# Transformer layer: causal attention and top-two expert feed-forward on 4096 tokens

A Trainium2 kernel in raw Bass, and a series of changes to it. Each change is traced through the code, then its result is given.

The kernel runs in stages: it normalizes and transposes the tokens, forms queries, keys, values and routing, runs the experts, attends, and projects the result. In `stage_attend` a loop over 16 heads walks 36 units of `QUADS`; PE computes scores from bf16 pieces into `psS`, ScalarE applies `Exp` into `probs`, and PE accumulates four 32-row groups of products in `psO`. ScalarE copies `psO` to `oT`, `turn` sums the four groups into `psN` through a matmul with `sel`, and `normalize` on DVE divides by the denominators and writes `attn`. During the same head, DVE and PE find the score maxima of the next head and pass them through `psMT`, a bf16 view of other columns of `psN`. Within a stage, order between engines comes from counted semaphores, most of which `start_counts` raises to `START`.

## The inputs

The reference program's inputs, by name, type and shape:

~~~text
L0_attn_hidden_states: float32 [1, 4096, 256]
L0_attn_c_attn_w: float32 [256, 768]
L0_attn_c_attn_b: float32 [768]
L0_attn_c_proj_w: float32 [256, 256]
L0_attn_c_proj_b: float32 [256]
L0_ffn_router_w: float32 [8, 256]
L0_ffn_w1: float32 [8, 256, 1024]
L0_ffn_w2: float32 [8, 1024, 256]
~~~

## The kernel

This version passes the check below. Parts that the changes do not touch are left out, as marked.

~~~python
import numpy as np
import concourse.bass as bass
from concourse import mybir
P = 128
F32 = mybir.dt.float32
BF16 = mybir.dt.bfloat16
I32 = mybir.dt.int32
ALU = mybir.AluOpType
ACT = mybir.ActivationFunctionType
AX = mybir.AxisListType.X
S, D, H, HD = 4096, 256, 16, 16
E, F, CAP = 8, 1024, 1280
TOPK = 2
NT = S // P
CH = 512
NCH = S // CH
KD = D // P
KF = F // P
VW = HD + 1
NB = 72
JG = 20
NEG = -1.0e37
FAR = float(1 << 20)
EPS = 1e-5
SPLIT = 3
PAIRS = 6
AUG = PAIRS * HD + SPLIT
QUADS = [(qt, b) for qt in range(NCH - 1, -1, -1) for b in range(qt + 1)]
NQ = len(QUADS)
TILES = [(i, c) for c in range(NCH - 1, -1, -1) for i in range(4 * c, NT)]
NTL = len(TILES)
FIRST_EARLY = min(t for t, (i, c) in enumerate(TILES) if c < 2)
START = 1
CREDIT = 2
RING = 3
def const_layout():
    at, cols = {}, 0
    for name, width in (("ident", P), ("tri", P), ("sel", VW), ("mult", 3 * NT), ("eid", E), ("grid", JG),
                        ("block", NB), ("tok", NT), ("scan", TOPK * E * NT), ("maskT", 4 * P), ("maskS", P)):
        at[name] = (cols, width)
        cols += width
    return at, cols
def const_array():
    at, cols = const_layout()
    c = np.zeros((P, cols), np.float32)
    def put(name, value):
        a, w = at[name]
        c[:, a:a + w] = np.broadcast_to(value, (P, w))
    r = np.arange(P)
    put("ident", np.eye(P))
    put("tri", r[:, None] < r[None, :])
    sel = np.zeros((P, VW))
    for g in range(4):
        sel[32 * g + np.arange(VW), np.arange(VW)] = 1.0
    put("sel", sel)
    first, second = S // 3, 2 * S // 3
    pos = r[:, None] + P * np.arange(NT)[None, :]
    regions = [pos < first, (pos >= first) & (pos < second), pos >= second]
    put("mult", np.concatenate([np.float32(1.0) + np.float32(0.6) * g.astype(np.float32) for g in regions], 1))
    put("eid", np.arange(E) - E)
    put("grid", P * np.arange(JG))
    put("block", np.arange(NB))
    put("tok", pos)
    put("scan", (np.arange(TOPK * E * NT) % NT != 0))
    put("maskT", np.where(r[:, None] > np.arange(-3 * P, P)[None, :], NEG, 0.0))
    put("maskS", np.where(r[None, :] > r[:, None], NEG, 0.0))
    return c
def build(nc, x, w_attn, b_attn, b_qk, w_proj, b_proj, w_router, w1, w2, consts, out):
    at, CW = const_layout()
    from contextlib import ExitStack
    ctx = ExitStack()
    with ctx:
        def sb(name, shape, dt=F32, scope=ctx):
            return scope.enter_context(nc.sbuf_tensor(name, shape, dt))
        fresh = []
        def sem(name):
            fresh.append(ctx.enter_context(nc.semaphore(name)))
            return fresh[-1]
        def start_counts(pool):
            for s in fresh:
                pool.sem_inc(s, START)
            fresh.clear()
        def pool_dma_sems(name, n=2):
            return [ctx.enter_context(nc.semaphore(f"{name}{j}")) for j in range(n)]
        def sems(name, n=2):
            return [sem(f"{name}{j}") for j in range(n)]
        x_rows = x.rearrange("a s d -> (a s) d")
        out_rows = out.rearrange("a s d -> (a s) d")
        xn_dram = nc.dram_tensor("xn_scratch", [S, D], F32, kind="Internal").ap()
        qk_dram = nc.dram_tensor("qk_scratch", [2, SPLIT, D, S], BF16, kind="Internal").ap()
        list_dram = nc.dram_tensor("list_scratch", [NB * P, 1], F32, kind="Internal").ap()
        y_dram = nc.dram_tensor("y_scratch", [NB * P, D], F32, kind="Internal").ap()
        cst = sb("cst", [P, CW])
        def con(name):
            a, w = at[name]
            return cst[:, a:a + w]
# ... lines 97 to 116 left out
        def wait_apart(eng, name, semaphore, value):
            eng.wait_ge(semaphore, value)
            eng.sem_inc(passed[name], 1)
# ... lines 120 to 135 left out
        def stage_tokens():
            scope = ExitStack()
            with scope:
# ... lines 139 to 142 left out
                psT = [scope.enter_context(nc.psum_tensor(f"psT{j}", [P, KD, CH], F32)) for j in range(2)]
                psV = scope.enter_context(nc.psum_tensor("psV", [P, 4, CH], F32))
# ... lines 145 to 154 left out
                def _(sp):
                    sp.dma_start(cst[:], consts).then_inc(s_const, 16)
                    sp.dma_start(wv[:, :, 0:D], w_attn[:, 2 * D:3 * D].rearrange("(k p) n -> p k n", p=P)).then_inc(s_const, 16)
                    sp.dma_start(wv[:, :, D:D + E], w_router.rearrange("(k p) e -> p k e", p=P)).then_inc(s_const, 16)
                    sp.dma_start(bv[:], b_attn[:, 2 * D:3 * D].to_broadcast([P, D])).then_inc(s_const, 16)
                    with sp.Fori(0, NCH // 2) as i:
                        for j in (0, 1):
                            sp.wait_ge(xn_ready[j], START + 4 * i)
                            sp.dma_start(x_st[j], x_blocks[bass.ds(2 * i + j, 1)].rearrange("c p b d -> (c p) b d")).then_inc(x_loaded[j], 16)
                            sp.dma_start(w1_sb[:, :, bass.ds(2 * i + j, 1), :].rearrange("p k e f -> p (k e) f"),
                                         w1_dram[bass.ds(2 * i + j, 1)].rearrange("e p k f -> (e p) k f")).then_inc(w1_loaded, 16)
                    sp.dma_start(wqk[:], w_attn[:, 0:2 * D].rearrange("(k p) n -> p k n", p=P)).then_inc(s_const, 16)
                    sp.dma_start(bqk[:], b_qk).then_inc(s_const, 16)
                    sp.dma_start(wp[:], w_proj.rearrange("(k p) n -> p k n", p=P)).then_inc(s_const, 16)
                    sp.dma_start(bp[:], b_proj.to_broadcast([P, D])).then_inc(s_const, 16)
                @block.gpsimd
                def _(pool):
                    start_counts(pool)
                    pool.memset(ones[:], 1.0).then_inc(s_pool0, 1)
                    pool.memset(eps[:], EPS).then_inc(s_pool0, 1)
                    pool.memset(v_all[:, :, :, HD:VW], 1.0).then_inc(s_pool0, 1)
                    with pool.Fori(0, NCH // 2) as i:
                        for j in (0, 1):
                            pool.wait_ge(xT_ready[j], START + 2 * i + 2)
                            pool.tensor_copy(xT_all[:, bass.ds(2 * i + j, 1), :].rearrange("p c x -> p (c x)"),
                                             xT_st[j].rearrange("p k s -> p (k s)")).then_inc(xT_kept[j], 1)
                def chunks(eng, first, both, last):
                    first()
                    with eng.Fori(0, NCH // 2 - 1) as i:
                        both(2 * i, i, 0)
                        both(2 * i + 1, i, 1)
                    both(NCH - 2, NCH // 2 - 1, 0)
                    last(NCH - 1, NCH // 2 - 1, 1)
                @block.vector
                def _(dve):
                    dve.wait_ge(s_const, START + 64)
                    dve.tensor_copy(identb[:], ident).then_inc(s_vec0, 1)
                    dve.tensor_copy(maskT[:], con("maskT")).then_inc(s_vec0, 1)
                    dve.tensor_copy(maskS[:], con("maskS")).then_inc(s_vec0, 1)
                    def normalize(n, i, j):
                        dve.wait_ge(x_loaded[j], START + 16 * i + 16)
                        for b in range(4):
                            dve.bn_stats(stats[j][:, b, :], x_st[j][:, b, :]).then_inc(st_ready, 1)
                        wait_apart(dve, "dve", st_ready, START + 4 * n + 4)
                        for b in range(4):
                            dve.bn_aggr(mv[j][:, b, :], stats[j][:, b, :]).then_inc(mv_ready[j], 1)
                        dve.wait_ge(std_ready[j], START + i + 1)
                        dve.reciprocal(rstd[j][:], std[j][:]).then_inc(rstd_ready, 1)
                        dve.wait_ge(rstd_ready, START + n + 1)
                        dve.wait_ge(xT_in_psum[j], START + i)
                        dve.wait_ge(xn_stored[j], START + 16 * i)
                        for b in range(4):
                            dve.tensor_scalar(xn_st[j][:, b, :], x_st[j][:, b, :], mv[j][:, b, 0:1],
                                              rstd[j][:, b:b + 1], ALU.subtract, ALU.mult).then_inc(xn_ready[j], 1)
                    def keep_turned(n, i, j):
                        dve.wait_ge(xT_in_psum[j], START + i + 1)
                        dve.wait_ge(xT_kept[j], START + i)
                        dve.wait_ge(v_in_psum, START + 2 * i)
                        dve.tensor_copy(xT_st[j][:, 1, :], psT[j][:, 1, :]).then_inc(xT_ready[j], 1)
                    def keep_values(n, i, j):
                        dve.wait_ge(v_in_psum, START + n + 1)
                        for b in range(4):
                            dve.tensor_tensor(v_all[:, :, bass.ds(4 * n + b, 1), 0:HD].rearrange("p h b d -> p h (b d)"),
                                              psV[:, b, 0:D].rearrange("p (h d) -> p h d", h=H),
                                              bv[:].rearrange("p (h d) -> p h d", h=H), ALU.add)
                        dve.tensor_copy(logits[:, bass.ds(4 * n, 4), :], psV[:, :, D:D + E]).then_inc(v_out, 1)
                    def both(n, i, j):
                        keep_turned(n, i, j)
                        normalize(n + 1, i + j, 1 - j)
                        keep_values(n, i, j)
                    def last(n, i, j):
                        keep_turned(n, i, j)
                        keep_values(n, i, j)
                    chunks(dve, lambda: normalize(0, 0, 0), both, last)
                @block.scalar
                def _(act):
                    act.wait_ge(s_pool0, START + 3)
                    def normalize(n, i, j):
                        act.wait_ge(mv_ready[j], START + 4 * i + 4)
                        act.wait_ge(rstd_ready, START + 2 * i)
                        act.activation(std[j][:], mv[j][:, :, 1], ACT.Sqrt, bias=eps[:, 0:1], scale=1.0).then_inc(std_ready[j], 1)
                        act.wait_ge(xn_ready[j], START + 4 * i + 4)
                        act.dma_start(xn_blocks[bass.ds(n, 1)].rearrange("c p b d -> (c p) b d"), xn_st[j]).then_inc(xn_stored[j], 16)
                    def keep_turned(n, i, j):
                        act.wait_ge(xT_in_psum[j], START + i + 1)
                        act.wait_ge(xT_kept[j], START + i)
                        act.wait_ge(v_in_psum, START + 2 * i)
                        act.copy(xT_st[j][:, 0, :], psT[j][:, 0, :]).then_inc(xT_ready[j], 1)
                    def both(n, i, j):
                        keep_turned(n, i, j)
                        normalize(n + 1, i + j, 1 - j)
                    chunks(act, lambda: normalize(0, 0, 0), both, keep_turned)
                    for j in (0, 1):
                        act.wait_ge(xn_stored[j], START + 16 * (NCH // 2))
                @block.tensor
                def _(pe):
                    pe.wait_ge(s_const, START + 64)
                    def turn(n, i, j):
                        pe.wait_ge(xn_ready[j], START + 4 * i + 4)
                        pe.wait_ge(xT_ready[j], START + 2 * i)
                        for k in range(KD):
                            for b in range(4):
                                ins = pe.transpose(psT[j][:, k, b * P:(b + 1) * P], xn_st[j][:, b, k * P:(k + 1) * P], ident)
                        ins.then_inc(xT_in_psum[j], 1)
                    def values(n, i, j):
                        pe.wait_ge(xT_ready[j], START + 2 * i + 2)
                        pe.wait_ge(v_out, START + n)
                        for b in range(4):
                            for k in range(KD):
                                ins = pe.matmul(psV[:, b, 0:D + E], xT_st[j][:, k, b * P:(b + 1) * P], wv[:, k, :],
                                                start=(k == 0), stop=(k == KD - 1))
                        ins.then_inc(v_in_psum, 1)
                    def both(n, i, j):
                        values(n, i, j)
                        turn(n + 1, i + j, 1 - j)
                    chunks(pe, lambda: turn(0, 0, 0), both, values)
        def stage_queries():
            scope = ExitStack()
            with scope:
# ... lines 274 to 298 left out
                psQ = [scope.enter_context(nc.psum_tensor(f"psQ{q}", [P, CH], F32)) for q in range(2)]
                psR = [scope.enter_context(nc.psum_tensor(f"psR{q}", [P, TOPK, NT, E], F32)) for q in range(2)]
# ... lines 301 to 303 left out
                ONEHOT_LINKS = 11
# ... lines 305 to 310 left out
                def _(sp):
# ... lines 312 to 315 left out
                    with sp.Fori(0, NCH // 2) as m:
# ... lines 317 to 321 left out
                        sp.dma_start(w2_sb[:, bass.ds(E // 2 + m, 1)].rearrange("p e k d -> p (e k) d"),
                                     w2_dram[bass.ds(E // 2 + m, 1)].rearrange("e p k d -> (e p) k d")).then_inc(w2_loaded, 16)
                    for q in range(2):
                        sp.wait_ge(q_stored[q], START + 16 * 2 * NCH)
                @block.gpsimd
                def _(pool):
# ... lines 328 to 331 left out
                    def scatter(i, first=False):
                        for k in range(TOPK):
                            if not first:
                                pool.wait_ge(listed[k], 16 * i)
                            pool.tensor_copy(sidx[k][:], slot_out[:, k, bass.ds(i, 1)]).then_inc(idx_ready, 1)
                            pool.tensor_copy(stok[k][:], con("tok")[:, bass.ds(i, 1)]).then_inc(idx_ready, 1)
                            wait_apart(pool, "pool", idx_ready, START + 4 * i + 2 * k + 2)
                            pool.indirect_dma_start(out=list_dram, out_offset=bass.IndirectOffsetOnAxis(ap=sidx[k][:, 0:1], axis=0),
# ... lines 340 to 364 left out
                def _(dve):
                    n = [0]
                    def link(ins):
                        n[0] += 1
                        ins.then_inc(route, 1)
                        dve.wait_ge(route, START + n[0])
                    def wide(a, shape):
                        return a.to_broadcast(shape)
                    eid = con("eid")
                    SH = [P, NT, E]
# ... lines 375 to 438 left out
                def _(pe):
                    pe.wait_ge(s_const, START + 128)
                    def count():
                        pe.wait_ge(route, START + ONEHOT_LINKS)
                        rows = onehot[:].rearrange("p k b e -> p (k b e)")
                        pe.matmul(psR[0][:].rearrange("p k b e -> p (k b e)"), con("tri"), rows, start=True, stop=True).then_inc(counted, 1)
                        pe.matmul(psR[1][:].rearrange("p k b e -> p (k b e)"), ones[:], rows, start=True, stop=True).then_inc(counted, 1)
                    count()
                    with pe.Fori(0, NCH) as i:
# ... lines 448 to 453 left out
        def stage_experts():
            scope = ExitStack()
            with scope:
# ... lines 457 to 464 left out
                psX = scope.enter_context(nc.psum_tensor("psX", [P, CH], F32))
                psH = scope.enter_context(nc.psum_tensor("psH", [P, F], F32))
                psHT = scope.enter_context(nc.psum_tensor("psHT", [P, KF, P], F32))
                psY = [scope.enter_context(nc.psum_tensor(f"psY{j}", [P, CH], F32)) for j in range(2)]
# ... lines 469 to 474 left out
                NI = NB // 2
                @block.sync
                def _(sp):
                    sp.dma_start(listed_rows[:], list_dram.rearrange("(b p) o -> b (p o)", p=P)).then_inc(list_loaded, 16)
                    with sp.Fori(0, NI) as i:
                        for j in (0, 1):
                            sp.wait_ge(y_ready, START + 2 * i + j + 1)
                            sp.dma_start(y_dram[bass.ds((2 * i + j) * P, P), :], y_sb[j][:]).then_inc(y_stored[j], 16)
                    for j in (0, 1):
                        sp.wait_ge(y_stored[j], START + 16 * NI)
                @block.gpsimd
                def _(pool):
                    start_counts(pool)
                    pool.wait_ge(tokens_ready, START + 1)
                    def gather(i, first=False):
                        for j in (0, 1):
                            if not first:
                                pool.wait_ge(x_turned, START + 2 * i - 1 + j)
                                pool.wait_ge(gathered[j], 16 * i)
                            pool.tensor_copy(gidx[j][:], tokens[:, bass.ds(2 * i + j, 1)]).then_inc(gidx_ready[j], 1)
                            wait_apart(pool, "pool", gidx_ready[j], START + i + 1)
                            pool.indirect_dma_start(out=xg[j][:], out_offset=None, in_=xn_dram,
# ... lines 497 to 505 left out
                    def x_copy(n, j):
                        dve.wait_ge(x_turned, START + n + 1)
                        dve.tensor_copy(xgT[j][:], psX[:, 0:D].rearrange("p (k t) -> p k t", k=KD)).then_inc(xgT_ready, 1)
# ... lines 509 to 521 left out
                    def gelu(n):
                        act.wait_ge(h_in_psum, START + n + 1)
                        act.wait_ge(h_turned, START + n)
                        act.activation(h_sb[:], psH[:], ACT.Gelu).then_inc(h_ready, 1)
                    def y_copy(n, i, j):
                        act.wait_ge(y_in_psum, START + n + 1)
                        act.wait_ge(y_stored[j], START + 16 * i)
                        act.copy(y_sb[j][:], psY[j][:, 0:D]).then_inc(y_ready, 1)
# ... lines 530 to 538 left out
                def _(pe):
                    pe.wait_ge(list_loaded, START + 16)
                    pe.transpose(psX[:, 0:NB], listed_rows[:], ident[0:NB, 0:NB]).then_inc(list_turned, 1)
                    pe.wait_ge(tokens_ready, START + 1)
                    def turn_x(n, i, j):
                        pe.wait_ge(gathered[j], 16 * i + 16)
                        pe.wait_ge(xgT_ready, START + n)
                        for k in range(KD):
                            ins = pe.transpose(psX[:, k * P:(k + 1) * P], xg[j][:, k * P:(k + 1) * P], ident)
                        ins.then_inc(x_turned, 1)
# ... lines 549 to 558 left out
                    def turn_h(n):
                        pe.wait_ge(h_ready, START + n + 1)
                        pe.wait_ge(hT_ready, START + n)
                        for k in range(KF):
                            ins = pe.transpose(psHT[:, k, :], h_sb[:, k * P:(k + 1) * P], ident)
                        ins.then_inc(h_turned, 1)
                    def second(n, i, j):
# ... lines 566 to 571 left out
                        for k in range(KF):
                            ins = pe.matmul(psY[j][:, 0:D], hT[:, k, :],
                                            w2_sb[:, bass.ds(expert, 1), k, :].rearrange("p e d -> p (e d)"),
                                            start=(k == 0), stop=(k == KF - 1))
                        ins.then_inc(y_in_psum, 1)
                    turn_x(0, 0, 0)
                    pe.wait_ge(w1_loaded, START + 16 * E)
                    first(0, 0)
                    turn_x(1, 0, 1)
                    pe.wait_ge(w2_loaded, START + 16 * E)
                    with pe.Fori(0, NI - 1) as i:
                        for j in (0, 1):
                            turn_h(2 * i + j)
                            first(2 * i + j + 1, 1 - j)
                            second(2 * i + j, i, j)
                            turn_x(2 * i + j + 2, i + 1, j)
                    turn_h(NB - 2)
                    first(NB - 1, 1)
                    second(NB - 2, NI - 1, 0)
                    turn_h(NB - 1)
                    second(NB - 1, NI - 1, 1)
        def stage_attend(attn, side):
            scope = ExitStack()
            with scope:
                qa = [sb(f"qa{j}", [AUG, S], BF16, scope=scope) for j in range(2)]
                ka = [sb(f"ka{j}", [AUG, S], BF16, scope=scope) for j in range(2)]
                vh = [sb(f"vh{j}", [P, NT, 32], scope=scope) for j in range(2)]
                probs = [sb(f"probs{j}", [P, 4, CH], scope=scope) for j in range(2)]
                oT = [sb(f"oT{j}", [P, CH], scope=scope) for j in range(2)]
                rden = sb("rden", [P, 4, 1], scope=scope)
                mxp = sb("mxp", [P, NT, NCH], scope=scope)
                nm = sb("nm", [P, NT], scope=scope)
                nr = sb("nr", [P, NT], scope=scope)
                nm3 = sb("nm3", [P, SPLIT, NT], BF16, scope=scope)
                mT = sb("mT", [SPLIT * NT, P], BF16, scope=scope)
                psS = scope.enter_context(nc.psum_tensor("psS", [P, RING, CH], F32))
                psM = scope.enter_context(nc.psum_tensor("psM", [P, RING, CH], F32))
                psO = scope.enter_context(nc.psum_tensor("psO", [P, CH], F32))
                psN = scope.enter_context(nc.psum_tensor("psN", [P, CH], F32))
                psMT = psN[:].bitcast(BF16)[0:SPLIT * NT, CH:CH + P]
                aug_ones, pads = sem("aug_ones"), sem("pads")
                late_loaded, early_loaded = sems("late_loaded"), sems("early_loaded")
                v_ready = sem("v_ready")
                s_ready, exp_done, pv_done = sem("s_ready"), sem("exp_done"), sem("pv_done")
                o_copied, o_turned, normed, recip = sem("o_copied"), sem("o_turned"), sem("normed"), sem("recip")
                m_ready, m_done, m_chain = sem("m_ready"), sem("m_done"), sem("m_chain")
                negm_ready, negm_turned, negm_copied, negm_loaded = (
                    sem("negm_ready"), sem("negm_turned"), sem("negm_copied"), sem("negm_loaded"))
                yg = [sb(f"yg{k}", [P, D], scope=scope) for k in range(TOPK)]
                xr = sb("xr", [P, D], scope=scope)
                yidx = [sb(f"yidx{k}", [P, 1], I32, scope=scope) for k in range(TOPK)]
                ygate = [sb(f"ygate{k}", [P, 1], scope=scope) for k in range(TOPK)]
                (y_here, xr_here), side_step = pool_dma_sems("side_rows"), sem("side_step")
                SIDE_STEPS = 9
                M_LINKS = 6
                NI = H // 2 - 1
                LATE, EARLY = 3 * 6 * 16, 6 * 16
                block = scope.enter_context(nc.Block())
                def heads(eng, step):
                    with eng.Fori(0, NI) as i:
                        step(2 * i, 0, 2 * i + 1, i)
                        step(2 * i + 1, 1, 2 * i + 2, i)
                    step(H - 2, 0, H - 1, NI)
                    step(H - 1, 1, None, NI)
                def tiles_of(u):
                    n = NQ - 3
                    return range(NTL * min(u, n) // n, NTL * min(u + 1, n) // n)
                def ends_tile(u):
                    return u == NQ - 1 or QUADS[u + 1][0] != QUADS[u][0]
                def places(u):
                    qt, b = QUADS[u]
                    if b < qt or qt == 0:
                        return [(g, 0, CH) for g in range(4)]
                    return [(0, 0, CH), (1, 0, 3 * P), (2, 0, 2 * P), (2, 2 * P, P)]
                widths = [[sum(w for n, _, w in places(u) if n == m) for m in range(places(u)[3][0] + 1)] for u in range(NQ)]
                first_unit = [sum(len(w) for w in widths[:u]) for u in range(NQ + 1)]
                NU = first_unit[NQ]
                def before(n):
                    return n - RING if n >= RING else max(m for m in range(NU) if m % RING == n) - NU
                @block.sync
                def _(sp):
                    def load(g, j, step):
# ... lines 654 to 657 left out
                        for which in range(SPLIT):
                            n = SPLIT - which
                            sp.dma_start(qa[j][r:r + n * HD, cols], qk_dram[0, 0:n, f, cols]).then_inc(loaded[j], 16)
                            sp.dma_start(ka[j][r:r + n * HD, cols],
                                         qk_dram[1, which:which + 1, f, cols].to_broadcast([n, HD, 2 * CH])).then_inc(loaded[j], 16)
                            r += n * HD
                    def negm(g, j):
                        sp.wait_ge(negm_copied, START + g + 1)
                        for c in range(SPLIT):
                            sp.dma_start(qa[j][PAIRS * HD + c:PAIRS * HD + c + 1, :].rearrange("c (b q) -> c b q", q=P),
                                         mT[c * NT:(c + 1) * NT, :]).then_inc(negm_loaded, 16)
# ... lines 669 to 682 left out
                def _(pool):
                    start_counts(pool)
                    for j in (0, 1):
                        pool.memset(ka[j][PAIRS * HD:AUG, :], 1.0).then_inc(aug_ones, 1)
                    pool.wait_ge(aug_ones, START + 2)
                    for j in (0, 1):
                        pool.memset(vh[j][:, :, VW:32], 0.0).then_inc(pads, 1)
                    pool.wait_ge(pads, START + 2)
                    for g in (0, 1):
                        pool.tensor_copy(vh[g][:, :, 0:VW], v_all[:, g]).then_inc(v_ready, 1)
                    def side_sum(n):
                        at_step = [0]
                        def after(ins, k=1):
                            ins.then_inc(side_step, 1)
                            at_step[0] += 1
                            wait_apart(pool, "pool", side_step, START + SIDE_STEPS * n + at_step[0])
                        cols = bass.ds(n, 1)
                        pool.dma_start(xr[:], x_rows[bass.ds(n * P, P), :]).then_inc(xr_here, 16)
                        for k in range(TOPK):
                            after(pool.tensor_copy(yidx[k][:], slot_in[:, k, cols]))
# ... lines 703 to 714 left out
                    def step(h, j, g, i):
                        side_sum(2 * h)
                        side_sum(2 * h + 1)
                        if g is not None and not isinstance(g, int):
                            pool.wait_ge(pv_done, START + NQ * h + NQ + CREDIT)
                            pool.tensor_copy(vh[j][:, :, 0:VW], v_all[:, bass.ds(h + 2, 1)].rearrange("p h b d -> p (h b) d")).then_inc(v_ready, 1)
                    heads(pool, step)
                @block.vector
                def _(dve):
# ... lines 724 to 726 left out
                    def tile(g, t):
                        i, c = TILES[t]
                        w = min(CH, (i + 1) * P - c * CH)
                        dve.wait_ge(m_ready, START + NTL * g + t + 1)
                        dve.tensor_reduce(mxp[:, i, c:c + 1], psM[:, t % RING, 0:w], AX, ALU.max).then_inc(m_done, 1)
                    def finish(g):
                        n = [0]
                        def link(ins):
                            n[0] += 1
                            ins.then_inc(m_chain, 1)
                            dve.wait_ge(m_chain, START + M_LINKS * g + n[0] + 1)
                        dve.wait_ge(m_done, START + NTL * g + NTL + RING)
                        link(dve.tensor_reduce(nm[:], mxp[:], AX, ALU.max))
                        link(dve.tensor_scalar(nm[:], nm[:], -1.0, None, ALU.mult))
                        dve.wait_ge(negm_turned, START + g)
                        link(dve.tensor_copy(nm3[:, 0, :], nm[:]))
                        link(dve.tensor_tensor(nr[:], nm[:], nm3[:, 0, :], ALU.subtract))
                        link(dve.tensor_copy(nm3[:, 1, :], nr[:]))
                        link(dve.tensor_tensor(nm3[:, 2, :], nr[:], nm3[:, 1, :], ALU.subtract))
                        assert n[0] == M_LINKS
                    def keep_negm(g):
                        dve.wait_ge(negm_turned, START + g + 1)
                        dve.wait_ge(negm_loaded, START + 16 * SPLIT * g)
                        dve.tensor_copy(mT[:], psMT).then_inc(negm_copied, 1)
                    def normalize(h, qt, q):
                        dve.wait_ge(o_turned, START + q + 1 + CREDIT)
                        o = psN[:, 0:P].rearrange("p (b d) -> p b d", b=4)
                        dve.reciprocal(rden[:], o[:, :, HD:VW]).then_inc(recip, 1)
                        dve.wait_ge(recip, START + q + 1)
                        dve.tensor_tensor(attn[:, 4 * qt:4 * qt + 4, bass.ds(h * HD, HD)], o[:, :, 0:HD],
                                          rden[:].to_broadcast([P, 4, HD]), ALU.mult).then_inc(normed, 1)
                    for t in range(NTL):
                        tile(0, t)
                    finish(0)
                    keep_negm(0)
                    def step(h, j, g, i):
                        for u in range(NQ + 2):
                            if g is not None and u < NQ:
                                for t in tiles_of(u):
                                    tile(g, t)
                                if u == NQ - 4:
                                    finish(g)
                                if u == NQ - 1:
                                    keep_negm(g)
                            if u >= 2 and ends_tile(u - 2):
                                qt = QUADS[u - 2][0]
                                normalize(h, qt, NCH * h + NCH - 1 - qt)
                    heads(dve, step)
                @block.scalar
                def _(act):
                    act.sem_inc(exp_done, RING)
                    def exps(h, u):
                        for m, w in enumerate(widths[u]):
                            n = first_unit[u] + m
                            act.wait_ge(s_ready, START + NU * h + n + 1)
                            if m == 0:
                                act.wait_ge(pv_done, START + NQ * h + u + 1)
                            act.activation(probs[u % 2][:, m, 0:w], psS[:, n % RING, 0:w], ACT.Exp).then_inc(exp_done, 1)
                    def o_copy(h, u):
                        q = NCH * h + NCH - 1 - QUADS[u][0]
                        act.wait_ge(pv_done, START + NQ * h + u + 1 + CREDIT)
                        act.wait_ge(o_turned, START + q + 1)
                        act.copy(oT[(NCH - 1 - QUADS[u][0]) % 2][:], psO[:]).then_inc(o_copied, 1)
                    def step(h, j, g, i):
                        for u in range(NQ):
                            exps(h, u)
                            if u >= 1 and ends_tile(u - 1):
                                o_copy(h, u - 1)
                        o_copy(h, NQ - 1)
                    heads(act, step)
                @block.tensor
                def _(pe):
# ... lines 799 to 802 left out
                    def tile(g, jg, t):
                        i, c = TILES[t]
                        w = min(CH, (i + 1) * P - c * CH)
                        diagonal = c == i // 4
                        pe.wait_ge(m_done, START + NTL * g + t + 1)
                        ins = pe.matmul(psM[:, t % RING, 0:w], qa[jg][0:PAIRS * HD, i * P:(i + 1) * P], ka[jg][0:PAIRS * HD, c * CH:c * CH + w],
                                        start=True, stop=not diagonal)
                        if diagonal:
                            ins = pe.matmul(psM[:, t % RING, w - P:w], identb[:], maskS[:], start=False, stop=True)
                        ins.then_inc(m_ready, 1)
                    def scores(h, j, u, g):
                        qt, b = QUADS[u]
                        m, col, w = places(u)[g]
                        n = first_unit[u] + m
                        kb = 4 * b + g
                        if col == 0:
                            pe.wait_ge(exp_done, START + NU * h + before(n) + 1 + RING)
                        out_at = psS[:, n % RING, :]
                        ins = pe.matmul(out_at[:, col:col + w], ka[j][:, kb * P:(kb + 1) * P],
                                        qa[j][:, (qt + 1) * CH - w:(qt + 1) * CH], start=True, stop=b < qt)
                        if b == qt:
                            m = P if w < CH or g == 0 else (g + 1) * P
                            ins = pe.matmul(out_at[:, col:col + m], identb[:], maskT[:, 4 * P - m:4 * P], start=False, stop=True)
                        if col + w == widths[u][places(u)[g][0]]:
                            ins.then_inc(s_ready, 1)
                    def products(h, j, u):
                        qt, b = QUADS[u]
                        pe.wait_ge(exp_done, START + NU * h + first_unit[u + 1] + RING)
                        if b == 0:
                            pe.wait_ge(o_copied, START + NCH * h + NCH - 1 - qt)
                        for g in range(4):
                            m, col, w = places(u)[g]
                            ins = pe.matmul(psO[32 * g:32 * g + 32, CH - w:CH], vh[j][:, 4 * b + g, :],
                                            probs[u % 2][:, m, col:col + w], start=(b == 0), stop=(b == qt),
                                            tile_position=(0, 32 * g))
                        ins.then_inc(pv_done, 1)
                    def turn(h, u, g):
                        qt = QUADS[u][0]
                        q = NCH * h + NCH - 1 - qt
                        pe.wait_ge(o_copied, START + q + 1)
                        pe.wait_ge(normed, START + q)
                        if g is not None:
                            pe.wait_ge(negm_copied, START + g + 1)
                        for b in range(4):
                            ins = pe.matmul(psN[:, 32 * b:32 * b + VW], oT[(NCH - 1 - qt) % 2][:, b * P:(b + 1) * P], con("sel"),
                                            start=True, stop=True)
                        ins.then_inc(o_turned, 1)
                    def turn_negm(g, n):
                        pe.wait_ge(m_chain, START + M_LINKS * g + M_LINKS + 1)
                        pe.wait_ge(normed, START + n)
                        pe.transpose(psMT, nm3[:].rearrange("p c b -> p (c b)"), identb[:]).then_inc(negm_turned, 1)
                    pe.wait_ge(late_loaded[0], START + LATE)
                    pe.wait_ge(early_loaded[0], START + EARLY)
                    for t in range(NTL):
                        tile(0, 0, t)
                    turn_negm(0, 0)
                    def step(h, j, g, i):
                        done = 0
                        for u in range(NQ + 2):
                            tiles = list(tiles_of(u)) if g is not None and u < NQ else []
                            for n in range(4):
                                for t in tiles[n * len(tiles) // 4:(n + 1) * len(tiles) // 4]:
                                    if t == 0:
                                        pe.wait_ge(late_loaded[1 - j], START + LATE * (i + 1 + j))
                                    if t == FIRST_EARLY:
                                        pe.wait_ge(early_loaded[1 - j], START + EARLY * (i + 1 + j))
                                    tile(g, 1 - j, t)
                                if u == 0 and n == 0:
                                    pe.wait_ge(negm_loaded, START + 16 * SPLIT * (h + 1))
                                    pe.wait_ge(v_ready, START + h + 1)
                                if u < NQ:
                                    scores(h, j, u, n)
                            if 1 <= u <= NQ:
                                products(h, j, u - 1)
                            if g is not None and u == NQ - 1:
                                turn_negm(g, NCH * h + done)
                            if u >= 2 and ends_tile(u - 2):
                                turn(h, u - 2, g if u > NQ - 1 else None)
                                done += 1
                    heads(pe, step)
        def stage_output(attn, side):
            scope = ExitStack()
            with scope:
# ... lines 886 to 888 left out
                psA = [scope.enter_context(nc.psum_tensor(f"psA{j}", [P, CH], F32)) for j in range(2)]
                psP = [scope.enter_context(nc.psum_tensor(f"psP{j}", [P, CH], F32)) for j in range(2)]
# ... lines 891 to 894 left out
                NI = NT // 2
                @block.sync
                def _(sp):
                    with sp.Fori(0, NI) as i:
                        for j in (0, 1):
                            sp.wait_ge(res_ready[j], START + i + 1)
                            sp.dma_start(out_rows[bass.ds((2 * i + j) * P, P), :], res[j][:]).then_inc(res_stored[j], 16)
                    for j in (0, 1):
                        sp.wait_ge(res_stored[j], START + 16 * NI)
                @block.gpsimd
                def _(pool):
                    start_counts(pool)
                    with pool.Fori(0, NI) as i:
                        for j in (0, 1):
                            pool.wait_ge(a_turned[j], START + i)
                            pool.tensor_copy(at_st[j][:], attn[:, bass.ds(2 * i + j, 1), :].rearrange("p b d -> p (b d)")).then_inc(staged[j], 1)
                @block.scalar
                def _(act):
                    with act.Fori(0, NI) as i:
                        for j in (0, 1):
                            act.wait_ge(a_turned[j], START + i + 1)
                            act.wait_ge(projected[j], START + i)
                            act.copy(aT[j][:], psA[j][:, 0:D].rearrange("p (k t) -> p k t", k=KD)).then_inc(aT_ready[j], 1)
                @block.vector
                def _(dve):
                    with dve.Fori(0, NI) as i:
                        for j in (0, 1):
                            dve.wait_ge(projected[j], START + i + 1)
                            dve.wait_ge(res_stored[j], START + 16 * i)
                            dve.tensor_tensor(res[j][:], psP[j][:, 0:D], side[:, bass.ds(2 * i + j, 1), :].rearrange("p b d -> p (b d)"),
                                              ALU.add).then_inc(res_ready[j], 1)
                @block.tensor
                def _(pe):
                    def turn(i, j):
                        pe.wait_ge(staged[j], START + i + 1)
                        pe.wait_ge(aT_ready[j], START + i)
                        for k in range(KD):
                            ins = pe.transpose(psA[j][:, k * P:(k + 1) * P], at_st[j][:, k * P:(k + 1) * P], ident)
                        ins.then_inc(a_turned[j], 1)
                    def project(i, j):
                        pe.wait_ge(aT_ready[j], START + i + 1)
                        pe.wait_ge(res_ready[j], START + i)
                        for k in range(KD):
                            ins = pe.matmul(psP[j][:, 0:D], aT[j][:, k, :], wp[:, k, :], start=(k == 0), stop=(k == KD - 1))
                        ins.then_inc(projected[j], 1)
# ... lines 940 to 955 left out
def kernel(L0_attn_hidden_states, L0_attn_c_attn_w, L0_attn_c_attn_b, L0_attn_c_proj_w, L0_attn_c_proj_b,
# ... lines 957 to 966 left out
    args = [nc.dram_tensor(n, a.shape, mybir.dt.from_np(a.dtype), kind="ExternalInput").ap() for n, a in arrays.items()]
    out = nc.dram_tensor("out", (1, S, D), F32, kind="ExternalOutput").ap()
# ... lines 969 to 972 left out
~~~

## The check

Each version is built for the chip and then run in the instruction-level simulator with its race detector on. The run must end, and the outputs must be finite and agree with the reference within bounds. A version can fail by a data race (a PSUM bank conflict among them), a semaphore race, a deadlock, NaN or inf, wrong values, a read of memory that it has not written, or a refusal by the build. The simulator fills memory that was never written with NaN and refuses most reads of bytes that still belong to an earlier tile.

## Change 1, to the kernel above

~~~diff
--- before.py
+++ after.py
@@ -35,7 +35,7 @@
 RING = 3
 def const_layout():
     at, cols = {}, 0
-    for name, width in (("ident", P), ("tri", P), ("sel", VW), ("mult", 3 * NT), ("eid", E), ("grid", JG),
+    for name, width in (("ident", P), ("tri", P), ("mult", 3 * NT), ("eid", E), ("grid", JG),
                         ("block", NB), ("tok", NT), ("scan", TOPK * E * NT), ("maskT", 4 * P), ("maskS", P)):
         at[name] = (cols, width)
         cols += width
@@ -49,10 +49,6 @@
     r = np.arange(P)
     put("ident", np.eye(P))
     put("tri", r[:, None] < r[None, :])
-    sel = np.zeros((P, VW))
-    for g in range(4):
-        sel[32 * g + np.arange(VW), np.arange(VW)] = 1.0
-    put("sel", sel)
     first, second = S // 3, 2 * S // 3
     pos = r[:, None] + P * np.arange(NT)[None, :]
     regions = [pos < first, (pos >= first) & (pos < second), pos >= second]
@@ -598,6 +594,7 @@
                 vh = [sb(f"vh{j}", [P, NT, 32], scope=scope) for j in range(2)]
                 probs = [sb(f"probs{j}", [P, 4, CH], scope=scope) for j in range(2)]
                 oT = [sb(f"oT{j}", [P, CH], scope=scope) for j in range(2)]
+                osum = sb("osum", [P, 4, VW], scope=scope)
                 rden = sb("rden", [P, 4, 1], scope=scope)
                 mxp = sb("mxp", [P, NT, NCH], scope=scope)
                 nm = sb("nm", [P, NT], scope=scope)
@@ -613,7 +610,7 @@
                 late_loaded, early_loaded = sems("late_loaded"), sems("early_loaded")
                 v_ready = sem("v_ready")
                 s_ready, exp_done, pv_done = sem("s_ready"), sem("exp_done"), sem("pv_done")
-                o_copied, o_turned, normed, recip = sem("o_copied"), sem("o_turned"), sem("normed"), sem("recip")
+                o_copied, o_turned, o_summed, recip = sem("o_copied"), sem("o_turned"), sem("o_summed"), sem("recip")
                 m_ready, m_done, m_chain = sem("m_ready"), sem("m_done"), sem("m_chain")
                 negm_ready, negm_turned, negm_copied, negm_loaded = (
                     sem("negm_ready"), sem("negm_turned"), sem("negm_copied"), sem("negm_loaded"))
@@ -750,11 +747,13 @@
                         dve.tensor_copy(mT[:], psMT).then_inc(negm_copied, 1)
                     def normalize(h, qt, q):
                         dve.wait_ge(o_turned, START + q + 1 + CREDIT)
-                        o = psN[:, 0:P].rearrange("p (b d) -> p b d", b=4)
-                        dve.reciprocal(rden[:], o[:, :, HD:VW]).then_inc(recip, 1)
+                        groups = psN[:].rearrange("p (b g d) -> p b d g", b=4, g=4)
+                        dve.tensor_reduce(osum[:], groups[:, :, 0:VW, :], AX, ALU.add).then_inc(o_summed, 1)
+                        dve.wait_ge(o_summed, START + q + 1)
+                        dve.reciprocal(rden[:], osum[:, :, HD:VW]).then_inc(recip, 1)
                         dve.wait_ge(recip, START + q + 1)
-                        dve.tensor_tensor(attn[:, 4 * qt:4 * qt + 4, bass.ds(h * HD, HD)], o[:, :, 0:HD],
-                                          rden[:].to_broadcast([P, 4, HD]), ALU.mult).then_inc(normed, 1)
+                        dve.tensor_tensor(attn[:, 4 * qt:4 * qt + 4, bass.ds(h * HD, HD)], osum[:, :, 0:HD],
+                                          rden[:].to_broadcast([P, 4, HD]), ALU.mult)
                     for t in range(NTL):
                         tile(0, t)
                     finish(0)
@@ -840,16 +839,15 @@
                         qt = QUADS[u][0]
                         q = NCH * h + NCH - 1 - qt
                         pe.wait_ge(o_copied, START + q + 1)
-                        pe.wait_ge(normed, START + q)
+                        pe.wait_ge(o_summed, START + q)
                         if g is not None:
                             pe.wait_ge(negm_copied, START + g + 1)
                         for b in range(4):
-                            ins = pe.matmul(psN[:, 32 * b:32 * b + VW], oT[(NCH - 1 - qt) % 2][:, b * P:(b + 1) * P], con("sel"),
-                                            start=True, stop=True)
+                            ins = pe.transpose(psN[:, b * P:(b + 1) * P], oT[(NCH - 1 - qt) % 2][:, b * P:(b + 1) * P], ident)
                         ins.then_inc(o_turned, 1)
                     def turn_negm(g, n):
                         pe.wait_ge(m_chain, START + M_LINKS * g + M_LINKS + 1)
-                        pe.wait_ge(normed, START + n)
+                        pe.wait_ge(o_summed, START + n)
                         pe.transpose(psMT, nm3[:].rearrange("p c b -> p (c b)"), identb[:]).then_inc(negm_turned, 1)
                     pe.wait_ge(late_loaded[0], START + LATE)
                     pe.wait_ge(early_loaded[0], START + EARLY)
~~~

Four transposes of oT into psN and a DVE tensor_reduce into osum replace the sel matmul, and o_summed takes the place of normed. Two things are to be checked: whether each tensor_tensor in normalize has finished reading osum and rden before the next call rewrites them, and whether the transposes, now filling all of psN, stay ordered against writes and reads of psMT.

`normalize` now issues three DVE instructions: `tensor_reduce` writes `osum`, `reciprocal` writes `rden`, and `tensor_tensor` reads both and increments nothing. `QUADS` ends with qt = 1 in units 33 and 34 and qt = 0 in unit 35, so `step` calls `normalize` at u = 36 and u = 37, where `u < NQ` admits no tile between them. The second `tensor_reduce` waits only on `o_turned`. PE raised it after `o_summed` at START + q, reached by the first reduce; DVE's own `recip` wait reaches the first `reciprocal`. The `tensor_tensor` after it is covered by neither.

The Trainium skill's VectorE page calls the DRAIN between ops a start-to-start gap and not a data-visibility fence. So `osum` is rewritten unordered with its reader; `rden` is rewritten only later, after the new sum.

`psMT` covers fp32 columns 256 to 319 of `psN`. `turn_negm` waits for `o_summed` at START + 8h + 6, and the turns at u = 36 and 37 wait for `negm_copied`. That order stands; the race on `osum` remains.

Verdict: it fails with a data race.

Result: the version failed with a data race.

~~~text
RaceCondition: Single-core race (core 0)
WRITE(osum) without proper synchronization with prior op READ(osum) which is DVE instruction #772, but this WRITE is only synchronized with DVE instructions through #771.
Prior Instruction I-3725 : DVE TensorTensor out=[dt.float32@attn_set:R[DVE_tmp_3730][[8192, 128], [256, 4], [1, 16]]] in=[dt.float32@osum_set:[[68, 128], [17, 4], [1, 16]], dt.float32@rden_set:[[4, 128], [1, 4], [0, 16]]] op=AluOpType.mult 
Current Instruction I-3735 : DVE TensorReduce wait:S[o_turned]>=R[DVE_tmp_3732] out=[dt.float32@osum_set:[[68, 128], [1, 68]]] in=[dt.float32@psN_set:[[512, 128], [128, 4], [1, 17], [32, 4]]] op=AluOpType.add axis=AxisListType.X  update:S[o_summed]++1
~~~

## Change 2, to the kernel above

~~~diff
--- before.py
+++ after.py
@@ -35,7 +35,7 @@
 RING = 3
 def const_layout():
     at, cols = {}, 0
-    for name, width in (("ident", P), ("tri", P), ("sel", VW), ("mult", 3 * NT), ("eid", E), ("grid", JG),
+    for name, width in (("ident", P), ("tri", P), ("mult", 3 * NT), ("eid", E), ("grid", JG),
                         ("block", NB), ("tok", NT), ("scan", TOPK * E * NT), ("maskT", 4 * P), ("maskS", P)):
         at[name] = (cols, width)
         cols += width
@@ -49,10 +49,6 @@
     r = np.arange(P)
     put("ident", np.eye(P))
     put("tri", r[:, None] < r[None, :])
-    sel = np.zeros((P, VW))
-    for g in range(4):
-        sel[32 * g + np.arange(VW), np.arange(VW)] = 1.0
-    put("sel", sel)
     first, second = S // 3, 2 * S // 3
     pos = r[:, None] + P * np.arange(NT)[None, :]
     regions = [pos < first, (pos >= first) & (pos < second), pos >= second]
@@ -598,6 +594,7 @@
                 vh = [sb(f"vh{j}", [P, NT, 32], scope=scope) for j in range(2)]
                 probs = [sb(f"probs{j}", [P, 4, CH], scope=scope) for j in range(2)]
                 oT = [sb(f"oT{j}", [P, CH], scope=scope) for j in range(2)]
+                osum = sb("osum", [P, 4, VW], scope=scope)
                 rden = sb("rden", [P, 4, 1], scope=scope)
                 mxp = sb("mxp", [P, NT, NCH], scope=scope)
                 nm = sb("nm", [P, NT], scope=scope)
@@ -613,7 +610,8 @@
                 late_loaded, early_loaded = sems("late_loaded"), sems("early_loaded")
                 v_ready = sem("v_ready")
                 s_ready, exp_done, pv_done = sem("s_ready"), sem("exp_done"), sem("pv_done")
-                o_copied, o_turned, normed, recip = sem("o_copied"), sem("o_turned"), sem("normed"), sem("recip")
+                o_copied, o_turned, o_summed = sem("o_copied"), sem("o_turned"), sem("o_summed")
+                recip, normed = sem("recip"), sem("normed")
                 m_ready, m_done, m_chain = sem("m_ready"), sem("m_done"), sem("m_chain")
                 negm_ready, negm_turned, negm_copied, negm_loaded = (
                     sem("negm_ready"), sem("negm_turned"), sem("negm_copied"), sem("negm_loaded"))
@@ -750,10 +748,13 @@
                         dve.tensor_copy(mT[:], psMT).then_inc(negm_copied, 1)
                     def normalize(h, qt, q):
                         dve.wait_ge(o_turned, START + q + 1 + CREDIT)
-                        o = psN[:, 0:P].rearrange("p (b d) -> p b d", b=4)
-                        dve.reciprocal(rden[:], o[:, :, HD:VW]).then_inc(recip, 1)
+                        dve.wait_ge(normed, START + q)
+                        groups = psN[:].rearrange("p (b g d) -> p b d g", b=4, g=4)
+                        dve.tensor_reduce(osum[:], groups[:, :, 0:VW, :], AX, ALU.add).then_inc(o_summed, 1)
+                        dve.wait_ge(o_summed, START + q + 1)
+                        dve.reciprocal(rden[:], osum[:, :, HD:VW]).then_inc(recip, 1)
                         dve.wait_ge(recip, START + q + 1)
-                        dve.tensor_tensor(attn[:, 4 * qt:4 * qt + 4, bass.ds(h * HD, HD)], o[:, :, 0:HD],
+                        dve.tensor_tensor(attn[:, 4 * qt:4 * qt + 4, bass.ds(h * HD, HD)], osum[:, :, 0:HD],
                                           rden[:].to_broadcast([P, 4, HD]), ALU.mult).then_inc(normed, 1)
                     for t in range(NTL):
                         tile(0, t)
@@ -840,12 +841,11 @@
                         qt = QUADS[u][0]
                         q = NCH * h + NCH - 1 - qt
                         pe.wait_ge(o_copied, START + q + 1)
-                        pe.wait_ge(normed, START + q)
+                        pe.wait_ge(o_summed, START + q)
                         if g is not None:
                             pe.wait_ge(negm_copied, START + g + 1)
                         for b in range(4):
-                            ins = pe.matmul(psN[:, 32 * b:32 * b + VW], oT[(NCH - 1 - qt) % 2][:, b * P:(b + 1) * P], con("sel"),
-                                            start=True, stop=True)
+                            ins = pe.transpose(psN[:, b * P:(b + 1) * P], oT[(NCH - 1 - qt) % 2][:, b * P:(b + 1) * P], ident)
                         ins.then_inc(o_turned, 1)
                     def turn_negm(g, n):
                         pe.wait_ge(m_chain, START + M_LINKS * g + M_LINKS + 1)
~~~

The sel matmul becomes four transposes into psN plus a tensor_reduce into osum; turn waits on o_summed, while normalize and turn_negm wait on normed. Two things are to be checked: whether the waits on o_summed and normed order every rewrite of psN, osum and rden after its earlier readers, and whether turn writes the psMT columns of psN only after keep_negm has read them.

`turn` number q writes `psN` after `pe.wait_ge(o_summed, START + q)`, which needs q finished `tensor_reduce` reads, and nothing else in `normalize` reads `psN`. `osum` is read by `reciprocal` and `tensor_tensor`. Call q rewrites it after `dve.wait_ge(normed, START + q)`, so q `tensor_tensor` instructions have finished, each issued only after its `reciprocal` had met the `recip` wait. `rden` is rewritten behind the same `normed` wait. Inside a call, `o_summed` and `recip` at START + q + 1 order each write before its reads.

`psMT` covers fp32 columns 256 to 319 of `psN`. At u = 35, after six turns of the head, `turn_negm` waits for `normed` at START + 8h + 6, behind every earlier read. The turns at u = 36 and 37 receive `g` and wait for `negm_copied` at START + g + 1, raised by the copy in `keep_negm`. For g = 0, PE waits at u = 0 for `negm_loaded` at START + 48, raised by DMAs that `negm` issues after `negm_copied`. Each write follows its readers.

Verdict: it passes the check.

Result: the version passed the check.

## Change 3, on top of change 2

~~~diff
--- before.py
+++ after.py
@@ -35,7 +35,7 @@
 RING = 3
 def const_layout():
     at, cols = {}, 0
-    for name, width in (("ident", P), ("tri", P), ("mult", 3 * NT), ("eid", E), ("grid", JG),
+    for name, width in (("ident", P), ("tri", P), ("sel", VW), ("mult", 3 * NT), ("eid", E), ("grid", JG),
                         ("block", NB), ("tok", NT), ("scan", TOPK * E * NT), ("maskT", 4 * P), ("maskS", P)):
         at[name] = (cols, width)
         cols += width
@@ -849,7 +849,7 @@
                         ins.then_inc(o_turned, 1)
                     def turn_negm(g, n):
                         pe.wait_ge(m_chain, START + M_LINKS * g + M_LINKS + 1)
-                        pe.wait_ge(normed, START + n)
+                        pe.wait_ge(o_summed, START + n)
                         pe.transpose(psMT, nm3[:].rearrange("p c b -> p (c b)"), identb[:]).then_inc(negm_turned, 1)
                     pe.wait_ge(late_loaded[0], START + LATE)
                     pe.wait_ge(early_loaded[0], START + EARLY)
~~~

It puts a sel entry back into const_layout without filling it, and makes turn_negm wait on o_summed instead of normed. Two things are to be checked: whether o_summed at START + n covers every read of psN that must precede the transpose into psMT, and whether no remaining instruction depends on the contents of the sel columns of cst.

`turn_negm` runs at u = 35, after turns at u = 9, 16, 22, 27, 31 and 34, so n = 8h + 6. In `normalize` only `tensor_reduce` reads `psN`; `reciprocal` and `tensor_tensor` read `osum` and `rden`. `o_summed` at START + n therefore means that every turn issued so far has been read out. DVE makes the last of those calls at u = 34, before `keep_negm` at u = 35, so the count arrives without `turn_negm`. The preceding copy out of `psMT` is covered by the `negm_copied` waits in the previous head's turns, and for g = 0 by `negm_loaded` at START + 48. `normalize` keeps its own `normed` wait for `osum`.

The layout gives `sel` columns 256 to 272. `const_array` starts from `np.zeros`, and `sp.dma_start(cst[:], consts)` loads the whole array, so these columns hold zeros rather than unwritten bytes. `put` and `con` both look columns up in `at`, so `mult` and all later names shift by 17 in both. `turn` multiplies by `ident`, and no printed line calls `con("sel")`.

Verdict: it passes the check.

Result: the version passed the check.

## Change 4, to the kernel above

~~~diff
--- before.py
+++ after.py
@@ -49,10 +49,6 @@
     r = np.arange(P)
     put("ident", np.eye(P))
     put("tri", r[:, None] < r[None, :])
-    sel = np.zeros((P, VW))
-    for g in range(4):
-        sel[32 * g + np.arange(VW), np.arange(VW)] = 1.0
-    put("sel", sel)
     first, second = S // 3, 2 * S // 3
     pos = r[:, None] + P * np.arange(NT)[None, :]
     regions = [pos < first, (pos >= first) & (pos < second), pos >= second]
~~~

It deletes the lines of const_array that build and store sel, leaving the const_layout entry and the matmul in turn as they were. Two things are to be checked: whether the sel columns of cst hold the values with which turn sums the four groups of oT, and whether the denominators in psN that normalize passes to reciprocal are nonzero.

`const_layout` still reserves 17 columns for `sel`, 256 to 272. `const_array` begins with `c = np.zeros((P, cols), np.float32)` and now no `put` names them. `sp.dma_start(cst[:], consts)` copies the array whole, so `con("sel")` resolves to written memory that is zero everywhere. `turn` multiplies `oT` by it with `start=True, stop=True`: each of the 17 outputs of each of the four blocks is a sum of 128 products with zero, and it overwrites `psN` instead of adding to older data.

The ones in column `HD` of `v_all` make the rows 32g + 16 of `oT` carry the sums of exponentials, but weight zero drops them. Columns 32b + 16 of `psN` are the denominators that `o[:, :, HD:VW]` selects, and all four are 0 on each of the 128 partitions. `dve.reciprocal(rden[:], o[:, :, HD:VW])` divides by zero in every one of its 512 elements. The next `tensor_tensor` reads an infinite `rden`, broadcast to `[P, 4, HD]`, against zero numerators, so the first `normalize` call already produces nonfinite numbers.

Verdict: it produces NaN or inf.

Result: the version produced NaN or inf.

~~~text
NonfiniteError: rden has 8192 nonfinite elements, 100%
~~~

## Change 5, on top of change 2

~~~diff
--- before.py
+++ after.py
@@ -748,7 +748,6 @@
                         dve.tensor_copy(mT[:], psMT).then_inc(negm_copied, 1)
                     def normalize(h, qt, q):
                         dve.wait_ge(o_turned, START + q + 1 + CREDIT)
-                        dve.wait_ge(normed, START + q)
                         groups = psN[:].rearrange("p (b g d) -> p b d g", b=4, g=4)
                         dve.tensor_reduce(osum[:], groups[:, :, 0:VW, :], AX, ALU.add).then_inc(o_summed, 1)
                         dve.wait_ge(o_summed, START + q + 1)
@@ -849,7 +848,7 @@
                         ins.then_inc(o_turned, 1)
                     def turn_negm(g, n):
                         pe.wait_ge(m_chain, START + M_LINKS * g + M_LINKS + 1)
-                        pe.wait_ge(normed, START + n)
+                        pe.wait_ge(o_summed, START + n)
                         pe.transpose(psMT, nm3[:].rearrange("p c b -> p (c b)"), identb[:]).then_inc(negm_turned, 1)
                     pe.wait_ge(late_loaded[0], START + LATE)
                     pe.wait_ge(early_loaded[0], START + EARLY)
~~~

It removes the wait on normed from normalize and makes turn_negm wait on o_summed instead of normed. Two things are to be checked: whether the tensor_tensor of one normalize call is ordered before the next call's writes of osum and rden, and whether o_summed at START + n covers every read of psN that must precede the transpose into psMT.

The `tensor_tensor` of `normalize` reads `osum` and `rden` and increments `normed`, but no printed line waits on `normed` any more. Units 33 and 34 hold qt = 1 and unit 35 holds qt = 0, so `normalize` runs at u = 36 and again at u = 37, past `u < NQ`, with no tile, `finish` or `keep_negm` between. The second call's `tensor_reduce` waits for `o_turned`. That `turn` had waited for `o_summed` at START + q, an increment of the first call's reduce, two instructions before its `tensor_tensor`. The `recip` wait on DVE reaches only the `reciprocal`. Nothing thus orders the write of `osum` after the read by that `tensor_tensor`. Queue order does not either: the Trainium skill's VectorE page says the DRAIN between ops is not a data-visibility fence. `rden` is rewritten only after the new sum, so `osum` is met first.

For `turn_negm`, n = 8h + 6, and only `tensor_reduce` reads `psN` in `normalize`; six sums of this head and all earlier ones have finished at START + n. That place is ordered, while `osum` is raced.

Verdict: it fails with a data race.

Result: the version failed with a data race.

~~~text
RaceCondition: Single-core race (core 0)
WRITE(osum) without proper synchronization with prior op READ(osum) which is DVE instruction #772, but this WRITE is only synchronized with DVE instructions through #771.
Prior Instruction I-3726 : DVE TensorTensor out=[dt.float32@attn_set:R[DVE_tmp_3731][[8192, 128], [256, 4], [1, 16]]] in=[dt.float32@osum_set:[[68, 128], [17, 4], [1, 16]], dt.float32@rden_set:[[4, 128], [1, 4], [0, 16]]] op=AluOpType.mult  update:S[normed]++1
Current Instruction I-3736 : DVE TensorReduce wait:S[o_turned]>=R[DVE_tmp_3733] out=[dt.float32@osum_set:[[68, 128], [1, 68]]] in=[dt.float32@psN_set:[[512, 128], [128, 4], [1, 17], [32, 4]]] op=AluOpType.add axis=AxisListType.X  update:S[o_summed]++1
~~~

## Change 6, on top of change 3

~~~diff
--- before.py
+++ after.py
@@ -35,7 +35,7 @@
 RING = 3
 def const_layout():
     at, cols = {}, 0
-    for name, width in (("ident", P), ("tri", P), ("sel", VW), ("mult", 3 * NT), ("eid", E), ("grid", JG),
+    for name, width in (("ident", P), ("tri", P), ("mult", 3 * NT), ("eid", E), ("grid", JG),
                         ("block", NB), ("tok", NT), ("scan", TOPK * E * NT), ("maskT", 4 * P), ("maskS", P)):
         at[name] = (cols, width)
         cols += width
@@ -841,7 +841,7 @@
                         qt = QUADS[u][0]
                         q = NCH * h + NCH - 1 - qt
                         pe.wait_ge(o_copied, START + q + 1)
-                        pe.wait_ge(o_summed, START + q)
+                        pe.wait_ge(normed, START + q)
                         if g is not None:
                             pe.wait_ge(negm_copied, START + g + 1)
                         for b in range(4):
~~~

It drops the sel entry from const_layout again and makes turn wait on normed instead of o_summed. Two things are to be checked: whether normed at START + q can always be reached before turn needs it and covers the tensor_reduce read of psN, and whether const_array and every con slice of cst agree on the columns that follow tri.

The `tensor_tensor` that increments `normed` is issued after DVE has waited for `o_summed` and `recip` at START + q + 1. `normed` at START + q thus implies that q `tensor_reduce` reads of `psN` have finished. PE's turns stand at u = 9, 16, 22, 27, 31, 34, 36 and 37. At each u PE issues tiles, products and `turn_negm` before `turn`, and DVE runs its tiles, `finish` and `keep_negm` before `normalize`. Everything that DVE needs for call q - 1 was issued by PE before turn q. For the closest pair, the call at u = 36 stands behind `keep_negm`, whose `turn_negm` PE issued at u = 35 on sums already made at u = 34. No circle forms.

`tri` ends at column 256, and `mult` now begins there and takes 96 columns. `const_array` and `build` both call `const_layout`, and `put` and `con` both index by `at[name]`, so all later names move by 17 together. No `put("sel", ...)` exists in the version it starts from, and `turn` reads `ident`, so nothing printed looks up the missing entry.

Verdict: it passes the check.

Result: the version passed the check.
